# A change to a kernel

A Trainium2 kernel in raw Bass. Each change is traced through the code before it is run; then its result is given, and at the end why.

## The inputs

From the reference program:

~~~python
kernel_name = 'mk_cond_resid_d4_seqx_r8_055f47'
~~~

The reference program's inputs, by name, type and shape:

~~~text
x: float32 [8, 128, 512]
itok_B_2_6: int32 [8]
itok_B_1_7: int32 [8]
itok_B_0_23: int32 [8]
itok_Bx16_0_63: int32 [8, 16]
itok_B_207_1644: int32 [8]
L0_cond_W_gate: float32 [1376, 512]
L0_cond_W_up: float32 [1376, 512]
L0_cond_W_down: float32 [512, 1376]
L0_cond_A_gate: float32 [1, 16, 16, 512]
L0_cond_B_gate: float32 [1, 16, 1376, 16]
L0_cond_A_up: float32 [1, 16, 16, 512]
L0_cond_B_up: float32 [1, 16, 1376, 16]
L0_cond_A_down: float32 [1, 16, 16, 1376]
L0_cond_B_down: float32 [1, 16, 512, 16]
L1_cond_weight: float32 [512, 512]
L1_cond_bias: float32 [512]
L1_cond_lora_a_weights: float32 [8, 16, 512]
L1_cond_lora_b_weights: float32 [8, 512, 16]
L1_cond_scaling_factors: float32 [8]
L2_cond_W: float32 [512, 512]
L2_cond_b: float32 [512]
L2_cond_lora_As: float32 [32, 512, 16]
L2_cond_lora_Bs: float32 [32, 16, 512]
L3_cond_Wq: float32 [4096, 512]
L3_cond_Wk: float32 [1024, 512]
L3_cond_Wv: float32 [1024, 512]
L3_cond_Wo: float32 [512, 4096]
L3_cond_q_norm_w: float32 [128]
L3_cond_k_norm_w: float32 [128]
L3_cond_k_cache: float32 [64, 32, 8, 128]
L3_cond_v_cache: float32 [64, 32, 8, 128]
~~~

## The kernel

This version passes the check below. Parts that the changes do not touch are left out, as marked.

~~~python
from contextlib import ExitStack
import numpy as np
import concourse.bass as bass
from concourse import mybir
F32 = mybir.dt.float32
F32R = mybir.dt.float32r
I32 = mybir.dt.int32
ALU = mybir.AluOpType
ACT = mybir.ActivationFunctionType
AX = mybir.AxisListType
P = 128
B, S, H = 8, 128, 512
# ... lines 13 to 23 left out
D, HQ, HK = 128, 32, 8
REP = HQ // HK
PAGES, PSIZE, NPP = 64, 32, 16
L = NPP * PSIZE
LT = L // P
NK = L + S
JT = NK // P
G = 2
NPAIR = HK // G
HP = G * REP
# ... lines 34 to 39 left out
FIRST = 1
ROUND = 1.5 * 2.0 ** 23
class Count:
    def __init__(self, sem, base=0):
        self.sem, self.base, self.n = sem, base, 0
# ... lines 45 to 49 left out
def build_program(nc, a):
    x, out = a["x"], a["out"]
    x_scratch = nc.dram_tensor("x3_transposed", [B, P, 2 * KT * S], F32).ap()
    rope_scratch = nc.dram_tensor("rope_tables", [B, P, 4 * D], F32).ap()
    ctx = ExitStack()
    with ctx:
        def sem(name):
            return ctx.enter_context(nc.semaphore(name))
        def tensor(scope, name, shape, dt=F32):
            return scope.enter_context(nc.sbuf_tensor(name, shape, dt))
        bank = [ctx.enter_context(nc.psum_tensor(f"bank{i}", [P, 512], F32)) for i in range(2)]
        wide = [ctx.enter_context(nc.psum_tensor(f"wide{i}", [P, 1024], F32)) for i in range(2)]
        tail = [ctx.enter_context(nc.psum_tensor(f"tail{i}", [P, 512], F32)) for i in range(2)]
        ident = tensor(ctx, "ident", [P, P])
# ... lines 64 to 74 left out
        table = tensor(ctx, "table", [P, B, LT, P // PSIZE], I32)
# ... lines 76 to 84 left out
        row_kv = tensor(ctx, "row_kv", [P, B * LT], I32)
        kv_f = tensor(ctx, "kv_f", [P, B * LT])
        scale1 = tensor(ctx, "scale1", [P, 1])
        prime = tensor(ctx, "prime", [P, 20])
        seq_f = tensor(ctx, "seq_f", [P, B])
# ... lines 90 to 142 left out
        w_raw3 = arena[:, 0:HP * H].rearrange("p (t h) -> p t h", t=HP)
        wkv_raw = arena[:, HP * H:(HP + 2 * G) * H].rearrange("p (t h) -> p t h", t=2 * G)
        pr_flat = arena[:, (HP + 2 * G) * H:(HP + 2 * G) * H + HP * NK]
        pr = pr_flat.rearrange("p (h k) -> p h k", h=HP)
# ... lines 147 to 150 left out
        s_w = sem("pair_weights_loaded")
# ... lines 152 to 154 left out
        s_ropest = sem("rope_tables_stored")
        s_init = sem("out_started")
# ... lines 157 to 185 left out
        s_xs = sem("x_stored")
# ... lines 187 to 219 left out
        def tile(t, j):
            return t[:, j] if isinstance(j, int) else t[:, bass.ds(j, 1)].rearrange("p o n -> p (o n)")
        def half(c):
            return slice(c * TB, (c + 1) * TB)
        def quarter(i):
            return wide[i // 2][:, (i % 2) * TB:(i % 2 + 1) * TB]
# ... lines 226 to 230 left out
        gate_up_jobs = [j for i, t in enumerate((bgT, buT)) for j in spread((s_perm, i + 1), bgu_perm[i], FPART, FSUB, t[:, :])]
# ... lines 232 to 235 left out
        for i, t in enumerate((bdT, b1T)):
            late_jobs += spread((s_permo, i + 1), bo_perm[i], P, OSUB, t[:, :])
        def copy_jobs(eng, copy, which, uses, jobs):
            for i, (_, pieces, n, cols, dst) in enumerate(jobs):
                v = uses.take(i % 2)
                if i % 2 == which:
                    eng.wait_ge(m_full[which], v)
                    src = bank[which][0:n, 0:len(pieces) * P].rearrange("p (t c) -> p t c", c=P)
# ... lines 244 to 246 left out
        def gate_tile(name, j):
            return a[name][j * P:j * P + rows(j), :] if isinstance(j, int) else a[name][bass.ds(j * P, P), :]
        def down_tile(j):
            w = a["L0_cond_W_down"]
            return (w[:, j * P:j * P + rows(j)] if isinstance(j, int) else w[:, bass.ds(j * P, P)]).rearrange("(t p) f -> p t f", p=P)
        def load_gate_up(eng, j, buf):
            n = rows(j)
            for w, name in enumerate(("L0_cond_W_gate", "L0_cond_W_up")):
# ... lines 255 to 261 left out
        with nc.Block() as block:
            @block.sync
            def _(sp):
                sp.wait_ge(s_small, 16 * 5)
                for c in range(2):
                    sp.dma_start(x_tok[:, c * BLK:(c + 1) * BLK, :], x[c * BLK:(c + 1) * BLK].rearrange("b p h -> p b h")).then_inc(s_x[c], 16)
                for j in range(2):
                    load_gate_up(sp, j, j)
                for j in range(2):
                    load_down(sp, j, j)
                sp.dma_start(normw[:, 0, :], a["L3_cond_q_norm_w"].rearrange("(o d) -> o d", o=1).to_broadcast([P, D])).then_inc(s_in, 16)
                sp.dma_start(normw[:, 1, :], a["L3_cond_k_norm_w"].rearrange("(o d) -> o d", o=1).to_broadcast([P, D])).then_inc(s_in, 16)
                sp.dma_start(freq[:, :], a["inv_freq"].rearrange("(o d) -> o d", o=1).to_broadcast([P, D // 2])).then_inc(s_in, 16)
                sp.wait_ge(s_ropemade, 1)
                sp.dma_start(rope_scratch.rearrange("b p n -> p b n"), rope_all.rearrange("p b i j d -> p b (i j d)")).then_inc(s_ropest, 16)
                for c in range(2):
                    sp.wait_ge(s_xl, 2 * 2 * KT + (c + 1) * KT)
                    for i in range(c * BLK, (c + 1) * BLK):
                        sp.dma_start(x_scratch[i].rearrange("p (t c) -> p t c", t=2 * KT),
                                     xh[:, :, :, i * S:(i + 1) * S].rearrange("p i k c -> p (i k) c").bitcast(F32)).then_inc(s_xs, 16)
                    for i in range(c * BLK, (c + 1) * BLK):
                        sp.wait_ge(m_free[i % 2], back_uses(i))
                        sp.dma_start(out[i], x_tok[:, i, :]).then_inc(s_init, 16)
                sp.wait_ge(s_ropest, 16)
            @block.gpsimd
            def _(pool):
                nc.gpsimd.memset(ident[:, :], 0.0).then_inc(s_const, 1)
# ... lines 289 to 292 left out
                nc.gpsimd.affine_select(ident[:, :], ident[:, :], [[-1, P]], ALU.not_equal, 1.0, base=0,
# ... lines 294 to 303 left out
                def gather(dst, index, src, done):
                    nc.gpsimd.indirect_dma_start(
                        dst, None, src, bass.IndirectOffsetOnAxis(ap=index, axis=0)).then_inc(done, 16)
# ... lines 307 to 309 left out
                for i, name in enumerate(("L0_cond_B_gate", "L0_cond_B_up")):
# ... lines 311 to 318 left out
                for i, (index, src) in enumerate(((row_d, a["L0_cond_B_down"].rearrange("l a (p j) r -> (l a p) (j r)", j=OSUB)),
# ... lines 320 to 331 left out
                load_projections(nc, a, 0, w_raw3, wkv_raw, s_w)
            @block.tensor
            def _(pe):
# ... lines 335 to 339 left out
                def fill(i, pieces, n, cols):
                    begin(i)
                    for c, piece in enumerate(pieces):
                        m = piece.shape[0]
                        last = nc.tensor.transpose(bank[i][0:n, c * P:c * P + cols], piece, ident[0:m, 0:m])
                    uses.take(i)
                    last.then_inc(m_full[i], 1)
                def jobs_of(jobs):
                    for i, (wait, pieces, n, cols, _) in enumerate(jobs):
                        pe.wait_ge(*wait)
                        fill(i % 2, pieces, n, cols)
                def lora_rows(aT, c, t, masked):
                    if masked:
                        pe.wait_ge(s_mask, masked)
                    for k in range(KT):
                        last = nc.tensor.matmul(tail[t][:, :], aT(k), xT[:, k, half(c)], start=(k == 0), stop=(k == KT - 1))
# ... lines 356 to 369 left out
                for c in range(2):
                    for i, w in enumerate((agT, auT)):
# ... lines 372 to 379 left out
                def gate_use(j, buf):
# ... lines 381 to 385 left out
                    for c in range(2):
                        if not isinstance(j, int) or j:
                            pe.wait_ge(s_act, j * 2 + (c - 1))
                        for w, t in enumerate((tg_hl, tu_hl)):
                            out = wide[c][0:n, w * TB:(w + 1) * TB]
# ... lines 391 to 401 left out
                for c in range(2):
# ... lines 403 to 406 left out
                    def down_use(j, buf):
# ... lines 408 to 416 left out
                        ins = both_parts(tail[c][:, :], lambda i: ad_ring[0:n, buf, i, :], lambda i: act_hl[0:n, buf, i, :], first, end)
# ... lines 418 to 436 left out
                for n, (aT, w, bT, t) in enumerate(((lambda k: a1T[:, k, :], w1T, b1T, tu),
# ... lines 438 to 461 left out
            def _(act_e):
                ac = nc.scalar
                uses = Uses()
                for i, n in enumerate(("itok_B_2_6", "itok_B_1_7", "itok_B_0_23")):
                    act_e.dma_start(adapters[:, i, :], a[n].rearrange("(o b) -> o b", o=1).to_broadcast([P, B])).then_inc(s_small, 16)
                act_e.dma_start(seqlens[:, :], a["itok_B_207_1644"].rearrange("(o b) -> o b", o=1).to_broadcast([P, B])).then_inc(s_small, 16)
                act_e.dma_start(table[:, :, :, :].rearrange("p b t g -> p (b t g)"),
                                a["itok_Bx16_0_63"].rearrange("(o b) n -> o (b n)", o=1).to_broadcast([P, B * NPP])).then_inc(s_small, 16)
# ... lines 470 to 475 left out
                for c in range(2):
                    for k in range(KT):
                        act_e.wait_ge(m_full[k % 2], uses.take(k % 2))
                        ac.copy(xT[:, k, half(c)], bank[k % 2][:, :])
                        ac.copy(xh[:, 0, k, half(c)], bank[k % 2][:, :]).then_inc(m_free[k % 2], 1)
# ... lines 481 to 490 left out
                def gate_prepare(j, buf):
                    n = rows(j)
                    for w in range(2):
                        high(w, wT[:, buf, w, 0, :, 0:n], bank[w][:, :].rearrange("p (k c) -> p k c", k=KT)[:, :, 0:n])
                    if not isinstance(j, int) or j + 2 < FT:
                        load_gate_up(act_e, j + 2, buf)
                    for w, t in enumerate((bgT, buT)):
                        cols = t[:, j * P:j * P + n] if isinstance(j, int) else t[:, bass.ds(j * P, P)]
                        last = ac.copy(b_ring[:, buf, w, 0, 0:n], cols)
                    last.then_inc(s_ring, 1)
                def gate_use(j, buf):
                    n = rows(j)
                    for c in range(2):
                        act_e.wait_ge(s_gu, j * 2 + (c + 1))
                        ac.activation(silu[0:n, c, :], wide[c][0:n, 0:TB], ACT.Silu).then_inc(s_si, 1)
# ... lines 506 to 508 left out
                def w12_jobs(w):
                    for t in range(KT):
                        high(t % 2, w12_dst(w, t)[:, 0], bank[t % 2][:, :].rearrange("p (k c) -> p k c", k=KT))
# ... lines 512 to 516 left out
                for c in range(2):
                    def down_prepare(j, buf):
# ... lines 519 to 527 left out
                        high(buf, wdT[0:n, buf, 0, :], bank[buf][0:n, :])
# ... lines 529 to 543 left out
                for n in (1, 2):
                    for c in range(2):
                        updated(n, c)
                        for i in range(c * BLK, (c + 1) * BLK) if n == 2 else ():
                            v = uses.take(i % 2)
                            if i % 2 == 0:
                                act_e.wait_ge(m_full[0], v)
                                ac.copy(x_tok[:, i, :], bank[0][:, :]).then_inc(m_free[0], 1)
            @block.vector
            def _(dve):
# ... lines 554 to 576 left out
                for g in range(P // PSIZE):
                    last = v.tensor_scalar(picked[:, :, g], table[:, :, :, g].rearrange("p b t -> p (b t)"),
# ... lines 579 to 583 left out
                v.tensor_scalar(row_kv[:, :], kv_f[:, :], own1[:, 3:4], float(NPAIR), ALU.add, ALU.mult)
# ... lines 585 to 597 left out
                def mask_rows(dst, t, c, mask):
                    masks.n += 1
                    dve.wait_ge(s_tf, masks.value())
                    v.tensor_tensor(dst[:, half(c)].rearrange("p (b c) -> p b c", b=BLK), tail[t][:, :].rearrange("p (b c) -> p b c", b=BLK),
# ... lines 602 to 604 left out
                for c in range(2):
                    for i, t in enumerate((tg, tu)):
# ... lines 607 to 613 left out
                def gate_prepare(j, buf):
                    n = rows(j)
                    for w in range(2):
                        low(w, wT[:, buf, w, 1, :, 0:n], bank[w][:, :].rearrange("p (k c) -> p k c", k=KT)[:, :, 0:n], wT[:, buf, w, 0, :, 0:n])
                    dve.wait_ge(s_ring, j + 1)
                    for w, t in enumerate((bgT, buT)):
                        cols = t[:, j * P:j * P + n] if isinstance(j, int) else t[:, bass.ds(j * P, P)]
                        last = v.tensor_tensor(b_ring[:, buf, w, 1, 0:n], cols, b_ring[:, buf, w, 0, 0:n], ALU.subtract)
                    last.then_inc(s_ringlo, 1)
                def gate_use(j, buf):
                    n = rows(j)
                    for c in range(2):
                        dve.wait_ge(s_si, j * 2 + (c + 1))
                        v.tensor_tensor(tile(act, j)[0:n, half(c)], silu[0:n, c, :], wide[c][0:n, TB:2 * TB], ALU.mult).then_inc(s_act, 1)
# ... lines 628 to 635 left out
                def w12_jobs(w, tiles):
                    for t in tiles:
                        low(t % 2, w12_dst(w, t)[:, 1], bank[t % 2][:, :].rearrange("p (k c) -> p k c", k=KT), w12_dst(w, t)[:, 0])
                def update(n, c, bias):
                    for h in range(KT):
                        dve.wait_ge(s_grp, 2 * KT * n + KT * c + h + 1)
                        if bias is None:
                            ins = v.tensor_tensor(xT[:, h, half(c)], quarter(h), xT[:, h, half(c)], ALU.add)
                        else:
                            ins = v.scalar_tensor_tensor(xT[:, h, half(c)], quarter(h), bias[:, h:h + 1], xT[:, h, half(c)], ALU.add, ALU.add)
                        ins.then_inc(s_x1, 1)
                def low_x(n, c):
                    for h in range(KT):
                        dve.wait_ge(s_xh, 2 * KT * n + KT * c + h + 1)
                        v.tensor_tensor(xh[:, 1, h, half(c)], xT[:, h, half(c)], xh[:, 0, h, half(c)], ALU.subtract).then_inc(s_xl, 1)
                for c in range(2):
                    def down_prepare(j, buf):
                        n = rows(j)
                        dve.wait_ge(s_ah, j + (c * FT + 1))
                        v.tensor_tensor(ad_ring[0:n, buf, 1, :], tile(adT, j)[0:n, :], ad_ring[0:n, buf, 0, :], ALU.subtract)
                        v.tensor_tensor(act_hl[0:n, buf, 1, :], tile(act, j)[0:n, half(c)], act_hl[0:n, buf, 0, :], ALU.subtract).then_inc(s_al, 1)
                        low(buf, wdT[0:n, buf, 1, :], bank[buf][0:n, :], wdT[0:n, buf, 0, :])
                    in_steps(dve, uses, DOWN_STEP, down_prepare, lambda j, buf: None,
                             first=(lambda: low_x(0, 0)) if c else None)
                    mask_rows(tg, c, c, mask0)
                    if c == 0:
                        w12_jobs(w1T, (0, 1))
                        update(0, c, None)
                        w12_jobs(w1T, (2, 3))
                mask_rows(tu, 0, 0, mask1)
                update(0, 1, None)
                w12_jobs(w2T, range(KT))
                low_x(0, 1)
                dve.wait_ge(s_in, 48)
                v.tensor_copy(seq_f[:, :], seqlens[:, :])
                then(v.tensor_scalar(pos[:, :], seqlens[:, :], lane_f[:, 0:1], None, ALU.add))
                angle, turned = trig_out[:, 0, :, :], trig_out[:, 1, :, :]
                for b in range(B):
                    last = v.tensor_scalar(angle[:, b, :], freq[:, :], pos[:, b:b + 1], None, ALU.mult)
                then(last)
                c1 = np.float32(6.28125)
                c2 = np.float32(np.floor((TWO_PI - float(c1)) * 2.0 ** 21) / 2.0 ** 21)
                c3 = np.float32(TWO_PI - float(c1) - float(c2))
                for i, shift in ((0, 0.0), (1, 0.25)):
                    red = trig_in[:, i, :, :]
                    then(v.tensor_scalar(turned, angle, 1.0 / TWO_PI, shift, ALU.mult, ALU.add))
                    then(v.tensor_scalar(turned, turned, ROUND, ROUND, ALU.add, ALU.subtract))
                    then(v.scalar_tensor_tensor(red, turned, -float(c1), angle, ALU.mult, ALU.add))
                    then(v.scalar_tensor_tensor(red, turned, -float(c2), red, ALU.mult, ALU.add))
                    then(v.scalar_tensor_tensor(red, turned, -float(c3), red, ALU.mult, ALU.add))
                    then(v.tensor_scalar(red, red, shift * TWO_PI, 3.1415925, ALU.add, ALU.min))
                    then(v.tensor_scalar(red, red, -3.1415925, None, ALU.max))
                v.tensor_scalar(turned[:, 0, 0:1], pos[:, 0:1], 0.0, None, ALU.mult).then_inc(s_trig, 1)
                dve.wait_ge(s_bias, 32)
                update(1, 0, bias1)
                mask_rows(tu, 1, 1, mask1)
                low_x(1, 0)
                update(1, 1, bias1)
                mask_rows(tg, 0, 0, mask2)
                low_x(1, 1)
                dve.wait_ge(s_sincos, 1)
                hd = D // 2
                sin, cos = trig_out[:, 0, :, :], trig_out[:, 1, :, :]
                for i in range(2):
                    w1 = normw[:, i:i + 1, 0:hd].to_broadcast([P, B, hd])
                    w2 = normw[:, i:i + 1, hd:D].to_broadcast([P, B, hd])
                    v.tensor_tensor(rope_all[:, :, i, 0, 0:hd], cos, w1, ALU.mult)
                    v.tensor_tensor(rope_all[:, :, i, 0, hd:D], cos, w2, ALU.mult)
                    v.scalar_tensor_tensor(rope_all[:, :, i, 1, 0:hd], sin, -1.0, w2, ALU.mult, ALU.mult)
                    last = v.tensor_tensor(rope_all[:, :, i, 1, hd:D], sin, w1, ALU.mult)
                last.then_inc(s_ropemade, 1)
                update(2, 0, bias2)
                mask_rows(tg, 1, 1, mask2)
                low_x(2, 0)
                def to_tokens(c):
                    for i in range(c * BLK, (c + 1) * BLK):
                        n = uses.take(i % 2)
                        if i % 2 == 1:
                            dve.wait_ge(m_full[1], n)
                            v.tensor_copy(x_tok[:, i, :], bank[1][:, :]).then_inc(m_free[1], 1)
                to_tokens(0)
# ... lines 717 to 730 stand in the diff
    woT = tensor(ctx, "woT", [P, 2, HP, H], F32R)
    prT = tensor(ctx, "prT", [P, 2, JT, REP * S], F32R)
    wkvT = tensor(ctx, "wkvT", [P, 2, KT, 2 * G * D], F32R)
    xTb = tensor(ctx, "xTb", [P, 2, KT, S], F32R)
    k_raw = tensor(ctx, "k_raw", [P, NPP, G, PSIZE])
    key_no = tensor(ctx, "key_no", [P, L], mybir.dt.int16)
    v_raw = tensor(ctx, "v_raw", [P, JT, G * D])
    qk = tensor(ctx, "qk", [P, NH, D])
    vt = tensor(ctx, "vt", [P, 2, JT, G * D], F32R)
    oT = tensor(ctx, "oT", [P, 2, G, REP * S], F32R)
    wqT = tensor(ctx, "wqT", [P, 2, KT, QW], F32R)
    rows_now = tensor(ctx, "rows_now", [P, LT], I32)
    ra = tensor(ctx, "ra", [P, NH, D])
    rb = tensor(ctx, "rb", [P, REP + G, D])
    qT = tensor(ctx, "qT", [P, G, REP * S], F32R)
    kT = tensor(ctx, "kT", [P, G, NK], F32R)
    qT_low = oT[:, :, 0, :]
    kT_low = prT[:, :, :, :].rearrange("p i j c -> p (i j c)")[:, 0:G * NK].rearrange("p (g k) -> p g k", g=G)
    y = tensor(ctx, "y", [P, H])
    rope = tensor(ctx, "rope", [P, 4, D])
    bias = tensor(ctx, "bias", [P, NK])
    ss = tensor(ctx, "ss", [P, NH])
    var = tensor(ctx, "var", [P, NH])
    rs = tensor(ctx, "rs", [P, NH])
    nt = tensor(ctx, "nt", [P, NH])
    mx = tensor(ctx, "mx", [P, HP])
    nm = tensor(ctx, "nm", [P, HP])
    den = tensor(ctx, "den", [P, HP])
    rden = tensor(ctx, "rden", [P, HP])
    q_scale = tensor(ctx, "q_scale", [P, 2, NH])
    tick = tensor(ctx, "tick", [P, 4])
    s_xt = sem("xTb_loaded")
    s_ropel = sem("rope_loaded")
    s_high = sem("keys_and_queries_high_part_ready")
    s_k = sem("cached_keys_loaded")
    s_v = sem("cached_values_loaded")
    s_rowsnow = sem("rows_now_ready")
    s_rowskv = sem("pair_rows_ready")
    s_carry = sem("pool_waits_carried")
    s_keyno = sem("key_numbers_made")
    s_khi = sem("cached_keys_high_part_ready")
    s_klo = sem("cached_keys_low_part_ready")
    s_step = sem("dve_step3")
    s_wo = sem("out_weights_loaded")
    s_wohi = sem("out_weights_high_part_ready")
    s_whi = sem("weights_high_part_ready")
    s_vnew = sem("new_values_copied")
    s_vhi = sem("values_high_part_ready")
    s_vs = sem("values_split")
    s_phi = sem("probs_high_part_ready")
    s_kc = sem("new_keys_copied")
    s_q0 = sem("first_queries_copied")
    s_q1 = sem("second_queries_copied")
    s_rope = sem("rotated")
    s_sfull = sem("scores_full")
    s_sfree = sem("scores_masked")
    s_nm = sem("negative_max_ready")
    s_exp = sem("exp_done")
    s_rden = sem("denominator_ready")
    s_p = [sem(f"probs_ready{i}") for i in range(G)]
    s_pv = sem("values_summed")
    s_o = sem("values_copied")
    s_y = sem("out_share_full")
    s_yadd = sem("out_share_copied")
    s_out = sem("out_share_stored")
    s_added = sem("last_shares_added")
    s_ohi = sem("values_high_part_copied")
    t_full = [sem(f"probs_transposed{i}") for i in range(2)]
    t_free = [sem(f"probs_copied{i}") for i in range(2)]
    j_full = sem("new_probs_transposed")
    j_free = sem("new_probs_copied")
    w_full = [sem(f"weights_transposed{i}") for i in range(4)]
    w_free = [sem(f"weights_split{i}") for i in range(4)]
    c_full = [sem(f"chunk_full{i}") for i in range(2)]
    c_free = [sem(f"chunk_free{i}") for i in range(2)]
    LATE = 2
    SOON = HP - LATE
    NWJ = HP + 2 * G
    w_place = [tail[0][:, :], tail[1][:, :], wide[0][:, 0:H], wide[1][:, 0:H]]
    WP = NWJ // len(w_place)
    WC, WO = NWJ // 2, HP // 2
    FRONT, BACK = (3, 3), (1, 0)
    NHIGH = 3
    NSTEP = 22
    TURN = [FRONT[i] + BACK[i] for i in range(2)]
    def weight_jobs():
        for t in (*range(REP), *range(HP, NWJ), *range(REP, HP)):
            raw, dst, c = (w_raw, wqT, t) if t < HP else (wkv_raw, wkvT, t - HP)
            yield [raw[:, c, k * P:(k + 1) * P] for k in range(KT)], dst[:, :, :, c * P:(c + 1) * P]
# ... lines 820 to 826 stand in the diff
    def turns(eng, turn):
        turn(0, 0, [0, 0], True, False, "out", False, True)
        with eng.Fori(0, NPAIR - 1) as pair:
            with eng.Fori(0, B - 2) as last:
                turn(pair, last + 1, [pair * (B * TURN[i]) + last * TURN[i] + FRONT[i] for i in range(2)], True, True, None, True, True)
            turn(pair, B - 1, [pair * (B * TURN[i]) + ((B - 2) * TURN[i] + FRONT[i]) for i in range(2)], True, True, "next", True, True)
            turn(pair + 1, 0, [pair * (B * TURN[i]) + ((B - 1) * TURN[i] + FRONT[i]) for i in range(2)], True, True, "out", True, True)
        pair = NPAIR - 1
        done = [pair * B * TURN[i] + FRONT[i] for i in range(2)]
        with eng.Fori(0, B - 2) as last:
            turn(pair, last + 1, [last * TURN[i] + done[i] for i in range(2)], True, True, None, True, True)
        turn(pair, B - 1, [(B - 2) * TURN[i] + done[i] for i in range(2)], True, True, None, True, False)
        turn(NPAIR, 0, [(B - 1) * TURN[i] + done[i] for i in range(2)], False, True, None, False, False)
    def weights_done(pair, extra):
        return pair * (WO + WC) + (WP + (WO if extra == "next" else 0))
    def head(h):
        i = h if h < REP else h + G
        return slice(i, i + 1)
    def chunks(extra, h):
        if extra == "next":
            return [(i, job) for i, job in enumerate(weight_jobs()) if i * HP // NWJ == h]
        return [(h, out_job(h))] if extra == "out" else []
    with nc.Block() as block:
        @block.gpsimd
        def _(pool):
            for i, primed in enumerate((s_rowskv, s_vs, s_pv, s_carry, c_free[0], c_free[1], t_free[0], t_free[1],
                                        s_sfree, s_o, s_yadd, s_rope, s_p[0], s_p[1], s_klo)):
                nc.gpsimd.memset(prime[:, i:i + 1], 0.0).then_inc(primed, FIRST)
            nc.gpsimd.memset(prime[:, 17:18], 0.0).then_inc(s_sfull, HP)
            nc.gpsimd.iota(key_no[:, :], [[1, L]], base=0, channel_multiplier=0,
                           allow_small_or_imprecise_dtypes=True).then_inc(s_keyno, 1)
            nc.gpsimd.memset(bias[:, L:NK], 0.0).then_inc(s_keyno, 1)
            nc.gpsimd.memset(tick[:, 1:3], 0.0).then_inc(s_keyno, 1)
            pool.wait_ge(s_keyno, 3)
            NCARRY = 1 + 6 * B
            def carry(n):
                pool.wait_ge(s_carry, n + FIRST)
                nc.gpsimd.tensor_tensor(tick[:, 2:3], tick[:, 1:2], tick[:, 1:2], ALU.add).then_inc(s_carry, 1)
            def loads(pair, b, n):
                u = unit(pair, b)
                pool.wait_ge(s_rowskv, pair + FIRST)
                pool.wait_ge(s_sfull, u * HP + 1)
                pool.wait_ge(s_vs, u + FIRST)
                carry(n)
                nc.gpsimd.tensor_copy(rows_now[:, :], row_kv[:, bass.ds(b * LT, LT)]).then_inc(s_rowsnow, 1)
                pool.wait_ge(s_rowsnow, u + 1)
                carry(n + 1)
                pool.wait_ge(s_ropest, 16)
                nc.gpsimd.dma_start(rope[:, :, :].rearrange("p i d -> p (i d)"),
                                    rope_scratch[bass.ds(b, 1)].rearrange("o p n -> (o p) n")).then_inc(s_ropel, 16)
                for t in range(LT):
                    nc.gpsimd.indirect_dma_start(v_raw[:, t, :], None, v_rows,
                                                 bass.IndirectOffsetOnAxis(ap=rows_now[:, t:t + 1], axis=0)).then_inc(s_v, 16)
            def load_x(b):
                nc.gpsimd.dma_start(xTb[:, :, :, :].rearrange("p i k c -> p (i k c)"),
                                    x_scratch[bass.ds(b, 1)].rearrange("o p n -> (o p) n")).then_inc(s_xt, 16)
            def add_share(u, b, n):
                pool.wait_ge(s_yadd, u + 1 + FIRST)
                carry(n)
                nc.gpsimd.dma_start(out[bass.ds(b, 1)].rearrange("o p h -> (o p) h"), y[:, :], accum_op=ALU.add).then_inc(s_out, 16)
            def split_cached(pair, b, n, then_x, shared=True):
                u = unit(pair, b)
                if then_x is not None:
                    pool.wait_ge(s_q1, u + 1)
                    carry(n)
                    load_x(then_x)
                    n = n + 1
                pool.wait_ge(s_pv, u * G + FIRST)
                pool.wait_ge(s_khi, u + 1)
                if shared:
                    pool.wait_ge(s_out, u * 16 - 16)
                carry(n)
                nc.gpsimd.tensor_tensor(kT_low[:, :, 0:L].rearrange("p g (j s) -> p j g s", s=PSIZE), k_raw[:, :, :, :],
                                        kT[:, :, 0:L].rearrange("p g (j s) -> p j g s", s=PSIZE), ALU.subtract).then_inc(s_klo, 1)
                pool.wait_ge(s_vnew, u + 1)
                pool.wait_ge(s_v, u * (16 * LT) + 16 * LT)
                pool.wait_ge(s_sfull, u * HP + (HP + 1))
                carry(n + 1)
                nc.gpsimd.tensor_copy(vt[:, 0, :, :], v_raw[:, :, :]).then_inc(s_vhi, 1)
                pool.wait_ge(s_vhi, u + 1)
                nc.gpsimd.tensor_tensor(vt[:, 1, :, :], v_raw[:, :, :], vt[:, 0, :, :], ALU.subtract).then_inc(s_vs, 1)
            def load_output(pair, n):
                pool.wait_ge(s_whi, pair * NWJ + NWJ)
                carry(n)
                nc.gpsimd.dma_start(wo_raw, a["L3_cond_Wo"][:, bass.ds(pair * QW, QW)].rearrange("(t p) e -> p t e", p=P)).then_inc(s_wo, 16)
            def turn(pair, b, n, share, then_x, then_load=None):
                loads(pair, b, n)
                if share is not None:
                    add_share(unit(pair, b) - 2, share, n + 2)
                    n = n + 1
                if then_load:
                    then_load()
                split_cached(pair, b, n + 2, then_x, share is not None)
            pool.wait_ge(s_xs, 16 * B)
            load_x(0)
            pool.wait_ge(s_init, 16 * B)
            loads(0, 0, 0)
            load_output(0, 2)
            split_cached(0, 0, 3, 1, False)
            turn(0, 1, 6, None, 2)
            START = 11
            with pool.Fori(0, NPAIR - 1) as pair:
                n = pair * NCARRY + START
                turn(pair, 2, n, 0, 3, lambda: load_projections(nc, a, pair + 1, w_raw, wkv_raw, s_w))
                with pool.Fori(0, B - 4) as b:
                    turn(pair, b + 3, pair * NCARRY + b * 6 + (START + 6), b + 1, b + 4)
                turn(pair, B - 1, pair * NCARRY + (START + 6 * (B - 3)), B - 3, 0)
                m = pair * NCARRY + (START + 6 * (B - 2))
                loads(pair + 1, 0, m)
                add_share(unit(pair + 1, 0) - 2, B - 2, m + 2)
                load_output(pair + 1, m + 3)
                split_cached(pair + 1, 0, m + 4, 1)
                turn(pair + 1, 1, m + 7, B - 1, 2)
            pair = NPAIR - 1
            with pool.Fori(0, B - 3) as b:
                turn(pair, b + 2, b * 6 + (pair * NCARRY + START), b, b + 3)
            turn(pair, B - 1, pair * NCARRY + (START + 6 * (B - 3)), B - 3, None)
            n = pair * NCARRY + (START + 6 * (B - 2) - 1)
            for i in (2, 1):
                add_share(NPAIR * B - i, B - i, n + 2 - i)
                pool.wait_ge(s_out, 16 * (NPAIR * B - i + 1))
                nc.gpsimd.memset(tick[:, 3:4], 0.0).then_inc(s_added, 1)
# ... lines 949 to 958 stand in the diff
                with sp.Fori(0, B) as b:
                    load_keys(pair, b)
        @block.tensor
        def _(pe):
            def turn(pair, b, before, front, back, extra, projected, ahead):
                n, u = unit(pair, b), unit(pair, b - 1)
                full = [Count(c, before[i]) for i, c in enumerate(c_full)]
                def begin(i):
                    pe.wait_ge(c_free[i], full[i].value() + FIRST)
                first_turn = isinstance(b, int) and b == 0
                weights_now = weights_done(pair, "out") if front and first_turn else weights_done(NPAIR - 1 if first_turn else pair, "next")
                PASSES = ((0, 0), (0, 1), (1, 0))
                NPROD = KT * len(PASSES)
                AHEAD = [0] + [1 + 3 * h for h in range(HP - 1)] + [2 * NPROD]
                AHEAD_NEXT = [0] * 4 + [NPROD // 3 * i for i in range(1, HP - 3)] + [2 * NPROD]
                def project(i, w, first=0, count=NPROD):
                    if first == 0:
                        begin(i)
                    for step in range(first, first + count):
                        k, (x_part, w_part) = step // 3, PASSES[step % 3]
                        last = nc.tensor.matmul(bank[i][:, :], xTb[:, x_part, k, :], w[:, w_part, k, :],
                                                start=(step == 0), stop=(step == NPROD - 1))
                    if first + count == NPROD:
                        full[i].inc(last)
                first_two = ((0, wkvT), (1, wqT[:, :, :, 0:REP * D]))
                def project_ahead(first, end):
                    if first == 0 and end:
                        pe.wait_ge(s_xt, n * 16 + 32)
                    while first < end:
                        which, step = divmod(first, NPROD)
                        count = min(end - first, NPROD - step)
                        if extra == "next":
                            if step == 0:
                                for t in range(2):
                                    pe.wait_ge(w_free[t], weights_done(pair, extra) + (which + 1) * (WC // 3))
                            which = 1 - which
                        project(*first_two[which], step, count)
                        first += count
                def weights(i, pieces):
                    if i < 2 and back:
                        pe.wait_ge(*((s_o, u * G + G + FIRST) if i else (s_yadd, u + 1 + FIRST)))
                    pe.wait_ge(w_free[i % 2], weights_done(pair, extra) + i // 2)
                    for c, piece in enumerate(pieces):
                        last = nc.tensor.transpose(w_place[i % 2][:, c * P:(c + 1) * P], piece, ident[:, :])
                    last.then_inc(w_full[i % 2], 1)
                def transposes(i, pieces):
                    begin(i)
                    for c, piece in enumerate(pieces):
                        last = nc.tensor.transpose(bank[i][:, c * P:(c + 1) * P], piece, ident[:, :])
                    full[i].inc(last)
                def probs_of(g, j):
                    return [pr[:, g * REP + i, j * P:(j + 1) * P] for i in range(REP)]
                def probs_wide(g, w):
                    pe.wait_ge(s_p[0], u * SOON + (SOON if g else REP) + FIRST)
                    if g:
                        pe.wait_ge(s_p[1], u * LATE + LATE + FIRST)
                    pe.wait_ge(t_free[w], u * G + g + FIRST)
                    for c, piece in enumerate(probs_of(g, 2 * w) + probs_of(g, 2 * w + 1)):
                        last = nc.tensor.transpose(wide[w][:, c * P:(c + 1) * P], piece, ident[:, :])
                    last.then_inc(t_full[w], 1)
                def sums(g, j):
                    for v_part, p_part in ((0, 0), (0, 1), (1, 0)):
                        last = nc.tensor.matmul(tail[g][:, :], vt[:, v_part, j, g * D:(g + 1) * D], prT[:, p_part, j, :],
                                                start=(j == 0 and v_part + p_part == 0), stop=(j == JT - 1 and v_part == 1))
                    return last
                def values(g, w):
                    pe.wait_ge(t_free[w], u * G + g + 1 + FIRST)
                    for j in (2 * w, 2 * w + 1):
                        sums(g, j)
                def values_new(g):
                    if g == 0:
                        pe.wait_ge(j_free, u + 1)
                    else:
                        begin(0)
                    sums(g, JT - 1).then_inc(s_pv, 1)
                def score(h):
                    if h < 2:
                        pe.wait_ge(t_free[h], n * G + FIRST)
                        pe.wait_ge(s_sfree, n * HP + FIRST)
                    else:
                        pe.wait_ge(s_sfree, n * HP + (h - 1) + FIRST)
                    g, i = h // REP, h % REP
                    for c in range(2):
                        out = wide[h % 2][:, c * H:c * H + NK // 2]
# ... lines 1043 to 1056 left out
                if back:
                    pe.wait_ge(s_sfree, u * HP + HP + FIRST)
                    probs_wide(0, 0)
                    probs_wide(0, 1)
                    pe.wait_ge(s_o, u * G + FIRST)
                    pe.wait_ge(w_free[1], weights_now)
                    for c, piece in enumerate(probs_of(0, JT - 1)):
                        last = nc.tensor.transpose(tail[1][:, c * P:(c + 1) * P], piece, ident[:, :])
# ... lines 1065 to 1072 left out
                if back:
                    pe.wait_ge(s_yadd, u + FIRST)
                    pe.wait_ge(s_vs, u + 1 + FIRST)
# ... lines 1076 to 1086 left out
                def output(h0, m):
                    for h in range(h0, h0 + m):
                        if h % REP == 0:
                            pe.wait_ge(s_o, u * G + h // REP + 1 + FIRST)
                        for o_part, w_part in ((0, 0), (0, 1), (1, 0)):
                            last = nc.tensor.matmul(tail[0][:, :], oT[:, o_part, h // REP, (h % REP) * S:(h % REP + 1) * S], woT[:, w_part, h, :],
# ... lines 1093 to 1096 left out
                if front:
                    pe.wait_ge(s_rope, n * G + 1 + FIRST)
# ... lines 1099 to 1105 left out
                if front:
                    pe.wait_ge(s_rope, n * G + 2 + FIRST)
# ... lines 1108 to 1110 left out
                    pe.wait_ge(s_klo, n + 1 + FIRST)
                    for h in range(HP):
                        if h == REP:
                            pe.wait_ge(c_free[1], rotated + FIRST)
                        score(h)
                        for i, (pieces, _) in chunks(extra, h):
                            if i == 0:
                                pe.wait_ge(*((s_w, pair * 48 + 96) if extra == "next" else (s_wo, pair * 16 + 16)))
# ... lines 1119 to 1122 left out
            pe.wait_ge(s_w, 48)
            n_place = len(w_place)
            for i, (pieces, _) in enumerate(weight_jobs()):
                if i >= n_place:
                    pe.wait_ge(w_free[i % n_place], i // n_place)
                for c, piece in enumerate(pieces):
                    last = nc.tensor.transpose(w_place[i % n_place][:, c * P:(c + 1) * P], piece, ident[:, :])
# ... lines 1130 to 1132 left out
        def _(act):
# ... lines 1134 to 1137 left out
            def turn(pair, b, before, front, back, extra, projected, ahead):
                n, u = unit(pair, b), unit(pair, b - 1)
# ... lines 1140 to 1143 left out
                def squares(i, h0, m):
                    for h in range(m):
                        head = bank[i][:, h * D:(h + 1) * D]
# ... lines 1147 to 1151 left out
                def high_probs(g, w):
                    act.wait_ge(t_full[w], u * G + g + 1)
                    ac.copy(prT[:, 0, 2 * w:2 * w + 2, :], wide[w][:, :].rearrange("p (j c) -> p j c", j=2)).then_inc(s_phi, 1)
                def copy_values(g):
                    act.wait_ge(s_pv, u * G + g + 1 + FIRST)
                    ac.copy(oT[:, 0, g, :], tail[g][:, :]).then_inc(s_ohi, 1)
                def exponential(h):
                    act.wait_ge(s_nm, n * HP + h + 1)
                    ac.activation(pr[:, h, :], pr[:, h, :], ACT.Exp, bias=nm[:, h:h + 1], scale=q_scale[:, 0, head(h)],
                                  accum_out=den[:, h:h + 1]).then_inc(s_exp, 1)
                def normalise(of, h):
# ... lines 1163 to 1166 left out
                    ac.activation(pr[:, h, :], pr[:, h, :], ACT.Copy, scale=rden[:, h:h + 1]).then_inc(s_p[h // SOON], 1)
                def new_keys_values(n):
                    arrive()
                    act.wait_ge(s_vs, n + FIRST)
                    ac.copy(v_raw[:, LT, :], bank[0][:, G * D:2 * G * D]).then_inc(s_vnew, 1)
                    act.wait_ge(s_rope, n * G + FIRST)
                    ac.copy(qk[:, REP:REP + G, :], bank[0][:, 0:G * D].rearrange("p (h d) -> p h d", d=D)).then_inc(s_kc, 1)
# ... lines 1174 to 1179 left out
                if back:
# ... lines 1181 to 1183 left out
                    ac.copy(prT[:, 0, JT - 1, :], tail[1][:, :]).then_inc(s_phi, 1)
                    for h in range(SOON, HP):
                        normalise(u, h)
                if front:
# ... lines 1188 to 1190 left out
                    ac.copy(qk[:, REP + G:NH, :], bank[0][:, :].rearrange("p (h d) -> p h d", d=D)).then_inc(s_q1, 1)
                    act.wait_ge(s_q1, n + 1)
                    squares(0, REP + G, REP)
                if back:
# ... lines 1195 to 1197 left out
                    ac.copy(prT[:, 0, JT - 1, :], bank[0][:, :]).then_inc(s_phi, 1)
                    copy_values(0)
                own = BACK[0] if back else 0
                if front:
                    act.wait_ge(s_k, n * (16 * NPP) + 16 * NPP)
# ... lines 1203 to 1205 left out
                if front:
                    high(1, 2, qT[:, 0, :], bank[1][:, :])
                    high(0, 3 + own, kT[:, :, L:NK], bank[0][:, 0:G * S].rearrange("p (g c) -> p g c", g=G))
                    high(1, 3, qT[:, 1, :], bank[1][:, :])
                if back:
                    act.wait_ge(*((s_klo, n + 1 + FIRST) if front else (s_added, 1)))
                    act.wait_ge(s_y, u + 1)
                    ac.copy(y[:, :], tail[0][:, :]).then_inc(s_yadd, 1)
                if front:
                    for h in range(HP):
                        for i, (_, dst) in chunks(extra, h):
# ... lines 1217 to 1226 left out
            for i, (_, dst) in enumerate(weight_jobs()):
# ... lines 1228 to 1230 left out
        def _(dve):
# ... lines 1232 to 1237 left out
            def turn(pair, b, before, front, back, extra, projected, ahead):
                n, u = unit(pair, b), unit(pair, b - 1)
# ... lines 1240 to 1247 left out
                def root_begin():
                    dve.wait_ge(c_free[0], before[0] + 2 + FIRST)
                    then(v.tensor_scalar(var[:, :], ss[:, :], 1.0 / D, EPS, ALU.mult, ALU.add))
                    then(v.tensor_scalar(rs[:, :].bitcast(I32), var[:, :].bitcast(I32), -0.5, float(0x5F3759DF), ALU.mult, ALU.add))
                def root_end():
                    x_, y_, t_ = var[:, :], rs[:, :], nt[:, :]
                    for _ in range(3):
# ... lines 1255 to 1268 left out
                def low_probs(g, w):
                    dve.wait_ge(s_phi, u * 6 + 3 * g + w + 1)
                    v.tensor_tensor(prT[:, 1, 2 * w:2 * w + 2, :], wide[w][:, :].rearrange("p (j c) -> p j c", j=2),
                                    prT[:, 0, 2 * w:2 * w + 2, :], ALU.subtract).then_inc(t_free[w], 1)
                def low_new(g):
                    dve.wait_ge(s_phi, u * 6 + 3 * g + 3)
                    src, done = (bank[0], c_free[0]) if g else (tail[1], j_free)
# ... lines 1276 to 1281 left out
                def mask_max(h, between):
                    dve.wait_ge(s_sfull, n * HP + h + 1 + HP)
                    v.memset(tick[:, 0:1], 0.0)
                    scores = wide[h % 2][:, :].rearrange("p (c k) -> p c k", c=2)[:, :, 0:NK // 2]
                    v.tensor_tensor_reduce(halves(pr[:, h, :]), scores, halves(bias[:, :]), 1.0, -3.0e38, ALU.add, ALU.max,
                                           mx[:, h:h + 1]).then_inc(s_sfree, 1)
                    between()
                    dve.wait_ge(s_sfree, n * HP + h + 1 + FIRST)
                    v.tensor_scalar(nm[:, h:h + 1], mx[:, h:h + 1], q_scale[:, 1, head(h)], None, ALU.mult).then_inc(s_nm, 1)
                def mask_keys():
                    then(v.tensor_scalar(bias[:, 0:L], key_no[:, :], seq_f[:, bass.ds(b, 1)], NEG, ALU.is_ge, ALU.mult))
# ... lines 1293 to 1299 left out
                def normalise(h):
                    dve.wait_ge(s_step, n * NSTEP + (NSTEP - SOON + h + 1))
                    v.tensor_scalar(pr[:, h, :], pr[:, h, :], rden[:, h:h + 1], None, ALU.mult).then_inc(s_p[0], 1)
                def low_values(g):
                    dve.wait_ge(s_ohi, u * G + g + 1)
                    v.tensor_tensor(oT[:, 1, g, :], tail[g][:, :], oT[:, 0, g, :], ALU.subtract).then_inc(s_o, 1)
                if front:
                    arrive()
                    v.tensor_copy(qk[:, 0:REP, :], bank[1][:, :].rearrange("p (h d) -> p h d", d=D)).then_inc(s_q0, 1)
# ... lines 1309 to 1331 left out
                if front:
                    rotate(REP + G, REP, ((REP + G, REP, 0),)).then_inc(s_rope, 1)
                    low(1, 1, qT_low[:, 0, :], bank[1][:, :], qT[:, 0, :])
                    low(2, 0, kT_low[:, :, L:NK], bank[0][:, 0:G * S].rearrange("p (g c) -> p g c", g=G), kT[:, :, L:NK])
                    mask_keys()
                    low(3, 1, qT_low[:, 1, :], bank[1][:, :], qT[:, 1, :])
                if extra == "next":
                    dve.wait_ge(s_v, (pair + 1) * (B * 16 * LT))
                    v.tensor_scalar(row_kv[:, :], row_kv[:, :], 1.0, None, ALU.add).then_inc(s_rowskv, 1)
                if front:
                    dve.wait_ge(s_p[1], n * LATE + FIRST)
                    for h in range(HP):
# ... lines 1344 to 1346 left out
                        for i, (_, dst) in chunks(extra, h):
# ... lines 1348 to 1357 left out
            for i, (_, dst) in enumerate(weight_jobs()):
                low_weights(s_whi, i + 1, i % len(w_place), dst)
            turns(dve, turn)
_NAMES = ["x", "itok_B_2_6", "itok_B_1_7", "itok_B_0_23", "itok_Bx16_0_63", "itok_B_207_1644",
# ... lines 1362 to 1366 left out
def kernel(**inputs):
# ... lines 1368 to 1371 left out
    arrays["k_pages"] = np.ascontiguousarray(inputs["L3_cond_k_cache"].reshape(PAGES, PSIZE, NPAIR, G, D).transpose(0, 2, 4, 3, 1)).reshape(
        PAGES * NPAIR, D, G * PSIZE)
# ... lines 1374 to 1379 left out
~~~

## The check

Each version is built for the chip and then run in the instruction-level simulator with its race detector on. The run must end, and the outputs must be finite and agree with the reference within bounds. A version can fail by a data race, a semaphore race, a deadlock, NaN or inf, wrong values, a read of memory that it has not written, or a refusal by the build. The simulator fills memory that was never written with NaN and refuses most reads of bytes that still belong to an earlier tile.

## Change 1, to the kernel above

~~~diff
--- before.py
+++ after.py
@@ -717,14 +717,14 @@
                 update(2, 1, bias2)
                 low_x(2, 1)
                 to_tokens(1)
-        build_attention(nc, a, ctx, tensor, sem, bank, wide, tail, ident, seq_f, row_kv, prime, w_raw3, wkv_raw, pr, s_w, s_ropest, s_xs, s_init, x_scratch, rope_scratch, out)
+        build_attention(nc, a, ctx, tensor, sem, bank, wide, tail, ident, seq_f, table, row_kv, prime, w_raw3, wkv_raw, pr, s_w, s_ropest, s_xs, s_init, x_scratch, rope_scratch, out)
 def load_projections(nc, a, pair, w_raw, wkv_raw, loaded):
     rows = HP * D
     nc.gpsimd.dma_start(w_raw, a["L3_cond_Wq"][bass.ds(pair * rows, rows)].rearrange("(t p) h -> p t h", p=P)).then_inc(loaded, 16)
     for i, w in enumerate(("L3_cond_Wk", "L3_cond_Wv")):
         nc.gpsimd.dma_start(wkv_raw[:, i * G:(i + 1) * G, :],
                             a[w][bass.ds(pair * (G * D), G * D)].rearrange("(t p) h -> p t h", p=P)).then_inc(loaded, 16)
-def build_attention(nc, a, ctx, tensor, sem, bank, wide, tail, ident, seq_f, row_kv, prime, w_raw3, wkv_raw, pr, s_w, s_ropest, s_xs, s_init, x_scratch, rope_scratch, out):
+def build_attention(nc, a, ctx, tensor, sem, bank, wide, tail, ident, seq_f, table, row_kv, prime, w_raw3, wkv_raw, pr, s_w, s_ropest, s_xs, s_init, x_scratch, rope_scratch, out):
     QW = HP * D
     w_raw = w_raw3
     wo_raw = w_raw[:, :, :].rearrange("p t h -> p (t h)").rearrange("p (t e) -> p t e", t=KT)
@@ -820,7 +820,6 @@
     def out_job(h):
         return [wo_raw[:, t, h * D:(h + 1) * D] for t in range(KT)], woT[:, :, h, :].rearrange("p i (t c) -> p i t c", t=KT)
     k_pages = a["k_pages"]
-    page_ids = a["itok_Bx16_0_63"]
     v_rows = a["L3_cond_v_cache"].rearrange("a s (e g) d -> (a s e) (g d)", g=G)
     def unit(pair, b):
         return pair * B + b
@@ -949,10 +948,11 @@
         @block.sync
         def _(sp):
             def load_keys(pair, b):
-                for j in range(NPP):
-                    page = sp.value_load(page_ids[bass.ds(b, 1), j:j + 1], min_val=0, max_val=PAGES - 1)
-                    if j == 0:
-                        sp.wait_ge(s_klo, unit(pair, b) + FIRST)
+                held = [sp.alloc_register() for _ in range(NPP)]
+                sp.load(held, table[0:1, bass.ds(b, 1), :, :].rearrange("p b t g -> p (b t g)"))
+                pages = [sp.snap(r, donate=True, min_val=0, max_val=PAGES - 1) for r in held]
+                sp.wait_ge(s_klo, unit(pair, b) + FIRST)
+                for j, page in enumerate(pages):
                     sp.dma_start(k_raw[:, j, :, :].rearrange("p g s -> p (g s)"),
                                  k_pages[bass.ds(page * NPAIR + pair, 1)].rearrange("o d n -> (o d) n")).then_inc(s_k, 16)
             with sp.Fori(0, NPAIR) as pair:
~~~

### Trace

1. The hunks, in order.
- Hunk 1: the call of `build_attention` and its signature gain `table` between `seq_f` and `row_kv`.
- Hunk 2: the DRAM view `page_ids = a["itok_Bx16_0_63"]` is removed.
- Hunk 3: in `load_keys` on the sync engine, sixteen `value_load`s from DRAM become sixteen allocated registers, one `sp.load` of `table[0:1, bass.ds(b, 1), :, :]`, and sixteen `snap`s. `sp.wait_ge(s_klo, unit(pair, b) + FIRST)` now follows all the loads, not just the first. The DMAs to `k_raw[:, j]` with `s_k` are unchanged.

2. Argument order. Both the call and the definition read `..., ident, seq_f, table, row_kv, prime, ...`, so the positions match. Inside `build_attention`, the printed tensors are `woT`, `prT`, `key_no` and so on, and none is named `table`. The removed name `page_ids` was read in the old `load_keys` only, as far as the printed lines show. The input array is still fetched under its own name by the scalar engine's DMA.

3. Is `table` still allocated when the second block runs? It is made by `tensor(ctx, "table", [P, B, LT, P // PSIZE], I32)`, so its scope is `ctx`. The call of `build_attention` sits inside `with ctx:`. `row_kv` and `seq_f` come from the same scope and are used in the second block. The bytes therefore belong to `table` throughout, and no new SBUF is taken.

4. Who writes `table`, and what? The scalar engine's queue issues a DMA of `a["itok_Bx16_0_63"]`, flattened `(b n)` and broadcast over P partitions, into `table` flattened `p (b t g)`. Sizes: B * LT * (P // PSIZE) = 8 * 4 * 4 = 128 elements per partition, and B * NPP = 8 * 16 = 128 from the source. Element `(b, t, g)` holds id `b * 16 + t * 4 + g`, which is id `j = 4t + g` of batch b.

5. Does the new read pick the same numbers? `table[0:1, bass.ds(b, 1), :, :]` is 1 x 1 x 4 x 4, and the rearrangement to `p (b t g)` gives [1, 16], contiguous, starting at element 16b. For b = 0 it is elements 0..15, for b = 3 it is 48..63, for b = 7 it is 112..127, ending exactly at the row's last element. Register `held[j]` gets page j, and `enumerate(pages)` hands page j to `k_raw[:, j, :, :]`. The old code had `page_ids[bass.ds(b, 1), j:j + 1]`, the same value. The dtype is I32 and the byte start 64b is aligned. Partition 0 carries a full copy because of the broadcast.

6. Is the DMA that fills `table` ordered before the sync engine's load? Incrementers of `s_small` printed: three adapter DMAs, `seqlens`, and `table`, 16 each, 80 in total. The sync engine begins the first block with `sp.wait_ge(s_small, 16 * 5)`. Only the full 80 satisfies it, so every one of the five has landed, including `table`. As the Trainium skill's page "DMA: Bandwidth & Descriptors" states, the full increment is what tells that the data has landed. The wait stands on the very engine that later reads, so the read-after-write is covered even without counting on the block's end.

7. Could a later write hit `table`? The printed vector code reads it, as in `v.tensor_scalar(picked[:, :, g], table[:, :, :, g]...`, with `picked` as the output. The second-block code writes `rows_now`, `row_kv`, `bias`, `tick`, and not `table`. `row_kv` is advanced per pair, but it is a separate tensor. Reads of `table` beside other reads of it need no order. Lines 555-583 are partly left out, and no printed line but the scalar engine's DMA that fills it makes `table` a destination.

8. What of the moved `s_klo` wait? Its job is to keep new keys out of `k_raw` until the pool's low-part subtraction has read the old ones. For unit 0 the wait is for 1, given by the prime memset. For unit 1 it is 2, after the first `split_cached`. For the last, unit 31, it is 32. Each time the wait still precedes all sixteen writes. Page loads touch neither `k_raw` nor `s_klo`, so moving fifteen of them ahead of it releases nothing. The subtraction reads both `k_raw` and `kT`, whose high part came from `k_raw` before `s_khi`, hence both readers are behind the wait.

9. Can the earlier loads create a cycle? The load waits on no semaphore that another engine raises in this block. `s_k` still gets 16 * 16 = 256 per unit, and the scalar engine's `act.wait_ge(s_k, n * (16 * NPP) + 16 * NPP)` asks for 256 at n = 0 and 32 * 256 = 8192 at n = 31. Unchanged counts.

10. Are registers overwritten while still needed? In iteration b + 1 `sp.load` rewrites `held` after the sixteen `dma_start`s of b on the same sequencer. The old loop reused its registers across iterations in the same way, and the issuing sequencer consumes the page number as it forms each DMA. Across trips, `snap` with `donate=True` is traced inside the loop body after the load, so no value is taken from before the load. The bounds 0..63 give `page * NPAIR + pair` at most 63 * 4 + 3 = 255, and `k_pages` has PAGES * NPAIR = 256 rows, in range.

11. Would the build refuse the sixteen-register load or the register pressure? Sixteen page registers, the two loop counters and address temporaries are now live together on sync. The old loop held one page at a time by name. `load_keys` is traced once, so the allocation is sixteen and not 512. The Trainium skill does not say how many registers a sequencer has or how many one load may fill. This remains the uncertain point, with no printed line showing an excess.

12. Weighing. The value path, the bounds, the fill order and the `k_raw` reuse all hold. The riskiest new access is the sync engine's read of `table`, and `sp.wait_ge(s_small, 16 * 5)` closes it. The residual doubt is a build refusal over registers. The forecast is that the version will pass.

Verdict before the run: it passes the check (chance of passing: 84 in 100).

### Result

The version was refused by the build.

~~~text
AssertionError: Could not infer assignee, please assign name explicitly.
If you expect this to work, check there's nothing on the line you expect the name to be lifted from after this particular callstack.
Slicing with [:] after the variable is created is a common issue.
  line 720, in build_program: build_attention(nc, a, ctx, tensor, sem, bank, wide, tail, ident, seq_f, table, row_kv, prime, w_raw3, wkv_raw, pr, s_w, s_ropest, s_xs, s_init, x_scratch, rope_scratch, out)
  line 948, in build_attention: @block.sync
  line 960, in _: load_keys(pair, b)
  line 951, in load_keys: held = [sp.alloc_register() for _ in range(NPP)]
~~~

## Trying a fix

The build stops while tracing the sync block: `load_keys(pair, b)` reaches `held = [sp.alloc_register() for _ in range(NPP)]`, and the register allocation, given no name, tries to lift one from the variable that receives it. The call is the element of a list comprehension; its result goes to a list slot, and `held` receives only the finished list of sixteen. There is no assignee to infer. The change brought in this line; the old `value_load` made its register without such a call here. No count of registers is in the message. The repair has to give each of the sixteen a name of its own. A loop with one variable would offer the same name sixteen times, so a name built from the index is surer, as the printed `sem(f"probs_ready{i}") for i in range(G)` does. `load_keys` is traced once, so the names occur once. No other `alloc_register` is printed.

~~~diff
--- before.py
+++ after.py
@@ -949,5 +949,5 @@
         def _(sp):
             def load_keys(pair, b):
-                held = [sp.alloc_register() for _ in range(NPP)]
+                held = [sp.alloc_register(f"key_page{j}") for j in range(NPP)]
                 sp.load(held, table[0:1, bass.ds(b, 1), :, :].rearrange("p b t g -> p (b t g)"))
                 pages = [sp.snap(r, donate=True, min_val=0, max_val=PAGES - 1) for r in held]
~~~

With a distinct name passed for each register, nothing is left to infer and the message should go. That the name is the first positional argument rests on the habit of `nc.semaphore(name)` and `nc.sbuf_tensor(name, shape, dt)`. The first fault may hide others: one `sp.load` into sixteen registers, the `snap` calls, or too many live registers with two loop counters. The data path, the `s_small` wait and the counts of `s_k` are unchanged, so a pass is more likely than not. Chance of passing: 75 in 100.

The patched version passed the check.

The pass confirms that sixteen explicit names, `key_page0` to `key_page15`, given as the first positional argument, are accepted, and that the one `sp.load`, the snaps and the live registers build and run in the simulator; the patched version was not run on a chip. The patch cures the fault for the check, adds no order and gives up no part of the change. No other printed line calls `alloc_register`.

## Why change 1 failed

The rule that decides the case comes from the message: a register allocated without a name takes it from a variable assigned on that line, and where none can be found the name has to be passed. That the list comprehension is what defeats the inference is a likely reading; the message states the failure and the line. Before the change the printed page loads used `sp.value_load(...)`, with no explicit `alloc_register()` call.

On a chip. The build refuses this version, so no program exists and nothing reaches a chip.

The trace in hindsight. Step 11 went wrong. It asked whether the build would refuse "the sixteen-register load or the register pressure" and weighed only how many registers are taken and live and how many one load may fill. It never examined the call `sp.alloc_register()` itself: no name argument, and placed inside a comprehension. The printed code gave a hint: the semaphores and SBUF tensors it shows are made with explicit strings, as in `sem("pair_weights_loaded")` or `tensor(ctx, "table", ...)`. That the builder lifts a missing name from the source line is known from the message, not from the printed code. The patched version keeps all sixteen registers and the one load and passes, so neither of the doubts in step 11 was the fault. Step 12's forecast of a pass rests on the same omission.

Step 10 says the old loop "reused its registers across iterations in the same way"; the printed lines show `value_load` and not how it allocates. The deciding recounts in steps 4, 5, 6, 8 and 9 hold: 128 ids, 16 per batch, 80 for `s_small`, `s_klo` up to 32, `s_k` 256 per unit.

To carry over. When a change adds a builder allocation without an explicit name, check that its result is assigned directly to a variable on that line, with nothing after the call, or pass the name. Here the call stood inside a list comprehension, and the builder could not infer a name and refused the kernel.
